# A change to a kernel

A Trainium2 kernel in raw Bass. Each change is traced through the code before it is run; then its result is given, and at the end why.

## The inputs

The reference program's inputs, by name, type and shape:

~~~text
x: float32 [4, 512, 256]
ctx_1024: float32 [4, 512, 256]
g_xattn: float32 [2]
g_ffn: float32 [2]
L0_xattn_W_q: float32 [256, 256]
L0_xattn_W_k: float32 [256, 256]
L0_xattn_W_v: float32 [256, 256]
L0_xattn_W_o: float32 [256, 256]
L0_ffn_scores: float32 [1024, 8]
L0_ffn_expert_weights: float32 [1024, 2]
L0_ffn_expert_indices: int32 [1024, 2]
L0_ffn_w1: float32 [8, 256, 1024]
L0_ffn_w2: float32 [8, 1024, 256]
L0_ffn_bias: float32 [256]
L1_xattn_Wq: float32 [256, 256]
L1_xattn_bq: float32 [256]
L1_xattn_Wk: float32 [256, 256]
L1_xattn_bk: float32 [256]
L1_xattn_Wv: float32 [256, 256]
L1_xattn_bv: float32 [256]
L1_xattn_Wo: float32 [256, 256]
L1_xattn_bo: float32 [256]
L1_ffn_w_gate: float32 [768, 256]
L1_ffn_w_up: float32 [768, 256]
L1_ffn_w_down: float32 [256, 768]
~~~

## The kernel

This version passes the check below. Parts that the changes do not touch are left out, as marked.

~~~python
from contextlib import ExitStack
import numpy as np
import concourse.bass as bass
from concourse import mybir
F32 = mybir.dt.float32
BF16 = mybir.dt.bfloat16
I32 = mybir.dt.int32
I16 = mybir.dt.int16
U16 = mybir.dt.uint16
U32 = mybir.dt.uint32
ALU = mybir.AluOpType
ACT = mybir.ActivationFunctionType
AX = mybir.AxisListType
P = 128
D = 256
KC = D // P
B, S = 4, 512
NT = B * S // P
TB = S // P
H, DK = 16, 16
G = 4
NG = H // G
E = 8
FF = 1024
FC = FF // P
ROUTED = 8
TOPK = 2
SLOT_TILES = ROUTED * TOPK + E - 1
QF = 768
QC = QF // P
BLOCK = 32
EPS = 1e-5
PARTS = 3
# ... lines 34 to 46 left out
def build_program(nc, io, out):
    with ExitStack() as ctx:
        def sb(name, shape, dt=F32):
            return ctx.enter_context(nc.sbuf_tensor(name, shape, dt))
        def sem(name):
            return ctx.enter_context(nc.semaphore(name))
        PS = ctx.enter_context(nc.psum_tensor("PS", [P, 8, 512], F32))
        BIG = sb("BIG", [P, 32768])
        KSt = sb("KSt", [P, 4 * G * S], BF16)
        Pt = sb("Pt", [P, 4096])
        X = sb("X", [P, NT, D])
# ... lines 58 to 69 left out
        mv = sb("mv", [P, NT, 2])
# ... lines 71 to 74 left out
        rstd = sb("rstd", [P, NT])
        guess = sb("guess", [P, NT], I32)
        shift = sb("shift", [P, NT])
# ... lines 78 to 92 left out
        before = sb("before", [P, ROUTED, E])
# ... lines 94 to 122 left out
        XNT = BIG[:, at:at + 1024].rearrange("p (c t) -> p c t", c=KC); at += 1024
        PT = BIG[:, at:at + 3072].bitcast(BF16).rearrange("p (j r t) -> p j r t", j=4, r=PARTS); at += 3072
        VB = BIG[:, at:at + TB * H * (DK + 1)].rearrange("p (t h d) -> p t h d", t=TB, h=H); at += TB * H * (DK + 1)
        RB = BIG[:, at:at + 1024].rearrange("p (j t) -> p j t", j=2); at += 1024
# ... lines 127 to 132 left out
        XN = Pt[:, :].rearrange("p (i n) -> p i n", i=NT)
# ... lines 134 to 145 left out
        awk_in = sem("awk_in")
# ... lines 147 to 159 left out
        xn_ready = sem("xn_ready")
# ... lines 161 to 163 left out
        qk_done = sem("qk_done")
        hi_done = sem("hi_done")
        r_done = sem("r_done")
        mid_done = sem("mid_done")
        lo_done = sem("lo_done")
        part_out = [sem(f"part_out{j}") for j in range(4)]
        v_done = sem("v_done")
        v_taken = sem("v_taken")
# ... lines 172 to 188 left out
        pv_zero = sem("pv_zero")
# ... lines 190 to 196 left out
        gp_consts = sem("gp_consts")
        ones_rows = sem("ones_rows")
# ... lines 199 to 204 stand in the diff
        ranks = sem("ranks")
        routed = sem("routed")
# ... lines 207 to 218 left out
        ht_ready = sem("ht_ready")
# ... lines 220 to 222 left out
        gathered = [sem(f"gathered{i}") for i in range(ROUTED)]
        combined = sem("combined")
# ... lines 225 to 279 left out
        PV = bank(6)
        RING = [bank(4), bank(5), bank(7)]
        TURNED_MAX = RING[0]
        TURNED_OUT = RING[1]
        LAST_MAX = RING[2]
        LAST_OUT = RING[2]
        def ring(i):
# ... lines 287 to 299 stand in the diff
            return bank((4 if kind == "q" and p < 2 else 2) + c)
        def context(layer, p):
            b = ORDER[layer][p]
            return CT_NEXT if layer and p == 0 else CT[:, :, b * S:(b + 1) * S]
        def weight(layer, which):
            return AW_NEXT[:, (which - 1) * KC:which * KC, :] if layer and which else AW[:, which * KC:(which + 1) * KC, :]
        def normed(layer, p):
            return XN_REST[p] if layer and p < 2 else XN[:, TB * ORDER[layer][p]:TB * ORDER[layer][p] + TB, :]
        linked = [0]
        def link(eng, ins):
            linked[0] += 1
            ins.then_inc(dve_link, 1)
            eng.wait_ge(dve_link, linked[0])
        def wait(eng, s, value):
            if not isinstance(value, int) or value > 0:
                eng.wait_ge(s, value)
# ... lines 316 to 356 left out
        FFN_A, FFN_B = range(0, 10), range(10, NT)
        FFN_PARTS = {"ffn_a": FFN_A, "ffn_b": FFN_B}
        ACT_B = range(13, NT)
        def x_tiles(some):
# ... lines 361 to 370 stand in the diff
        def norm_cols(name):
            part = FFN_PARTS.get(name, NORM_TILES[name])
            return slice(part[0], part[-1] + 1)
        assert B * TB == NT and ROUTED == 2 * TB
# ... lines 375 to 378 left out
        def load_weight(eng, layer, which, done):
            eng.dma_start(weight(layer, which), io["attn_w"][layer, which].rearrange("(c p) n -> p c n", p=P)).then_inc(done, 16)
        def load_context(eng, layer, p):
            b = ORDER[layer][p]
            eng.dma_start(context(layer, p),
# ... lines 384 to 388 left out
        @block.sync
        def _(sp):
# ... lines 391 to 397 stand in the diff
                                     PT[half * G * DK:(half + 1) * G * DK, j, :, :]).then_inc(part_out[j], 16)
            def store_values(layer, p):
                sp.wait_ge(v_taken, 2 * (B * layer + p + 1))
                sp.dma_start(v_dram[layer, p], VB[:, :, :, :]).then_inc(v_out, 16)
            def load_ones():
                sp.dma_start(KS[ROWS:ROWS + PARTS, :, :, :], ones_dram).then_inc(ones_back, 16)
            def prep(layer):
                n0 = B * layer
                store_parts(layer, "k", 0)
                store_values(layer, 0)
                if layer == 0:
                    sp.wait_ge(ones_kept, 16)
                    load_ones()
                store_parts(layer, "k", 1)
# ... lines 412 to 436 stand in the diff
                    load_quantised()
            def load_quantised():
# ... lines 439 to 445 left out
            def load_stack(layer, b, g):
                for first, k in RUNS:
                    dst = slice(first * DK, (first + k) * DK)
                    for stack, which, parts in ((QS, 0, slice(0, k)), (KS, 1, slice(PARTS - k, PARTS))):
                        run = qk_dram[layer, which, b, g, parts].rearrange("r (d h) t -> (r d) (h t)", h=G)
                        sp.dma_start(stack[dst, g, :, :].rearrange("p h t -> p (h t)"), run).then_inc(q_stack[g], 16)
# ... lines 452 to 459 stand in the diff
                        s = NG * n + g
                        if not last:
                            sp.wait_ge(st_done, 8 * (s + 1))
                            load_stack(layer, n + 1 - B * layer, g)
                            sp.wait_ge(pv_done, 4 * (s + 1))
                            load_v(layer, n + 1 - B * layer, g)
                over_batches(sp, layer, batch)
# ... lines 467 to 472 stand in the diff
            load_weight(sp, 0, 0, awq_in)
            load_x(2)
# ... lines 475 to 533 left out
        def _(gp):
# ... lines 535 to 541 left out
            gp.iota(tile_no[:, :], pattern=[[1, SLOT_TILES + 1]], base=0, channel_multiplier=0).then_inc(gp_consts, 1)
# ... lines 543 to 551 left out
            def gather(i):
                for k in range(TOPK):
# ... lines 554 to 589 stand in the diff
                gp.wait_ge(max_taken, 16 * (s + 1))
                wait(gp, max_turned, s)
                gp.tensor_tensor(MP[:, :, 0, :], MX[:, q, :, :], zero, ALU.subtract).then_inc(max_link, 1)
                gp.wait_ge(max_link, 3 * s + 1)
                gp.tensor_tensor(MD[:, :, :], MX[:, q, :, :], MP[:, :, 0, :], ALU.subtract).then_inc(max_link, 1)
                gp.wait_ge(max_link, 3 * s + 2)
                gp.tensor_tensor(MP[:, :, 1, :], MD[:, :, :], zero, ALU.subtract).then_inc(max_link, 1)
                gp.wait_ge(max_link, 3 * s + 3)
                gp.tensor_tensor(MP[:, :, 2, :], MD[:, :, :], MP[:, :, 1, :], ALU.subtract).then_inc(max_parts, 1)
# ... lines 599 to 608 left out
            def load_experts(n, g, first, last):
                if last:
                    load_w2(gp, g, w2_in)
                elif not first:
# ... lines 613 to 620 stand in the diff
                    gp.dma_start(xs_dram.rearrange("(t p) n -> p t n", p=P),
                                 zrow[:, :].unsqueeze(1).to_broadcast([P, SLOT_TILES + 1, D])).then_inc(zeroed, 16)
# ... lines 623 to 627 left out
            for i in range(ROUTED):
                gp.wait_ge(xn_ready, NORM_BASE["moe0"] + i + 1)
# ... lines 630 to 634 left out
            for i in range(NT):
                if i == 0:
                    gp.wait_ge(x_upd, NT)
                gp.tensor_tensor(X[:, i, :], X[:, i, :], bias_row[:, :], ALU.add).then_inc(biased, 1)
            gp.wait_ge(h_done, 2 * SLOT_TILES)
# ... lines 640 to 643 left out
            def add_bias(n, g, first, last):
                for i in range(TB * g, TB * g + TB) if first else ():
                    gp.tensor_tensor(X[:, i, :], X[:, i, :], bias_row[:, :], ALU.add).then_inc(biased, 1)
            attention(1, add_bias)
            steps = 0
            for k in range(3):
# ... lines 650 to 652 left out
                scale = ws[:, k, 1, 0:nb].unsqueeze(2).to_broadcast([P, nb, BLOCK])
                gp.tensor_tensor(wb, wb, factor, ALU.mult).then_inc(qw_step, 1)
                for first, op0, second, op1 in ((MAGIC, ALU.add, 1.0, ALU.mult),
                                                (MAGIC + 7.0, ALU.min, MAGIC - 8.0, ALU.max),
                                                (-MAGIC, ALU.add, 1.0, ALU.mult)):
# ... lines 658 to 660 left out
                steps += 1
                gp.wait_ge(qw_step, steps)
# ... lines 663 to 669 stand in the diff
            load_biases(act, 0)
            load_context(act, 0, 2)
            load_context(act, 0, 3)
            def norm(name):
# ... lines 674 to 718 stand in the diff
                wait(act, ot_turned, s - 1)
                act.activation(OT[:, q, :], PV, ACT.Copy).then_inc(ot_ready, 1)
            def copy_max(n, g, turned):
                act.wait_ge(max_turned, NG * n + g + 1)
                wait(act, max_rows[(g + 2) % NG], 16 * (n + g // 2))
                act.activation(MR[:, g % 2, :], turned[0:PARTS * G, 0:S // 2].bitcast(BF16),
                               ACT.Copy).then_inc(max_copied, 1)
            def load_max_rows(n, g):
                act.wait_ge(max_copied, NG * n + g + 1)
                act.dma_start(QS[ROWS:ROWS + PARTS, g, :, :], MR[:, g % 2, :]).then_inc(max_rows[g], 16)
            def attention(layer):
                copy_max(B * layer, 0, TURNED_MAX)
                load_max_rows(B * layer, 0)
                def batch(n, first, last):
                    for g in range(NG):
                        s = NG * n + g
                        for kc in range(TB):
                            u = 4 * s + kc
                            for half in range(2):
                                act.wait_ge(st_done, 2 * u + half + 1)
                                wait(act, pv_done, u - 1)
                                act.activation(PP[:, 2 * (kc % 2) + half, :, :].rearrange("p h t -> p (h t)"),
                                               ST[half], ACT.Exp, scale=DK ** -0.5).then_inc(exp_done, 1)
# ... lines 742 to 769 left out
            def expert_tile(m, q, t):
# ... lines 771 to 773 left out
                act.activation(M["ys"][:, q, :], bank(4 + q)[:, 0:D], ACT.Copy).then_inc(ys_ready, 1)
# ... lines 775 to 783 left out
            with act.Fori(1, (SLOT_TILES - 3) // 2) as m:
                for q in range(2):
                    act.wait_ge(ys_out[q], 16 * m)
                    expert_tile(m, q, None)
# ... lines 788 to 795 stand in the diff
            def write_norm(some):
                for i in some:
                    t = x_tile(1, i)
                    act.activation(XF[:, t, :], X[:, t, :], ACT.Identity, scale=rstd[:, i:i + 1],
                                   bias=shift[:, i:i + 1]).then_inc(xf_act, 1)
            def copy_nx(p):
                b = ORDER[1][p]
                for c in range(KC):
                    act.wait_ge(nx_turned, KC * p + c + 1)
                    act.activation(Q["xt"][:, c, b * S:(b + 1) * S], bank(p % 2 * 2 + c), ACT.Copy).then_inc(nxt_ready, 1)
# ... lines 806 to 816 left out
            for p in range(B):
                b = ORDER[1][p]
                for c in range(KC):
                    ap = Q["xt"][:, c, b * S:(b + 1) * S]
                    act.activation(ap, ap, ACT.Identity, scale=sc[:, F_X:F_X + 1],
                                   bias=magic[:, 0:1]).then_inc(q_magic, 1)
# ... lines 823 to 836 left out
            def scale_up(some):
                for i in some:
                    act.wait_ge(scales, 3)
                    wait(act, prod_done, PIECES + 1 + i - UPS + 1 if i >= UPS else 0)
                    act.activation(ups_piece(i), piece(Q["up"], i) if i < PIECES - 1 else pair_banks(i), ACT.Copy,
                                   scale=sc[:, F_U:F_U + 1]).then_inc(up_int, 1)
            act.wait_ge(scales, 2)
            for i in range(PIECES + 2):
# ... lines 845 to 847 left out
                if i > 0:
                    act.wait_ge(gate_int, i)
                    wait(act, sig_round, i - SIGS)
                    act.activation(sig_piece(i - 1), whole_piece(i - 1), ACT.Sigmoid,
                                   scale=sc[:, S_G:S_G + 1]).then_inc(sig_done, 1)
# ... lines 853 to 856 left out
            for i in range(PIECES):
                wait(act, prod_done, PIECES + 1 + i - SIGS + 1 if i >= SIGS else 0)
                act.activation(whole_piece(i + SIGS), piece(Q["gate"], i), ACT.Copy,
                               scale=sc[:, F_2:F_2 + 1]).then_inc(gate_scaled, 1)
                scale_up(range(UP_EARLY + i, min(UP_EARLY + i + 1, PIECES)))
            act.wait_ge(scales, 5)
            for i in range(NT):
                act.activation(tokens(i), tokens(i), ACT.Identity, scale=sc[:, F_O:F_O + 1],
                               bias=magic[:, 0:1]).then_inc(o_scaled, 1)
        @block.vector
        def _(dve):
# ... lines 868 to 911 left out
            def norm_stats(tiles, name):
                for i in tiles:
                    if name in ("first0", "first1") and i % TB == 0:
                        dve.wait_ge(x_in[i // TB], 16)
                    last = dve.bn_stats(stats[:, i, :], X[:, i, :])
                return last
            def late_stats(some):
                for i in some:
                    last = dve.bn_stats(stats[:, i, :], X[:, x_tile(1, i), :])
                return last
            def norm(name, left=None):
                link(dve, norm_stats(NORM_TILES[name] if left is None else left, name))
                norm_var(name)
                link(dve, norm_rstd(name))
                for i in NORM_TILES[name]:
                    norm_write(XN, i, i).then_inc(xn_ready, 1)
            def norm_var(name):
                for i in FFN_PARTS.get(name, NORM_TILES[name]):
                    last = dve.bn_aggr(mv[:, i, :], stats[:, i, :])
                link(dve, last)
                cols = norm_cols(name)
                dve.tensor_scalar(ve[:, cols], mv[:, cols, 1], EPS, None, ALU.add).then_inc(ln_var, 1)
            def root_norm(name):
                cols = norm_cols(name)
                tiles = NORM_TILES[name]
                for i in tiles:
                    last = dve.bn_aggr(mv[:, i, :], stats[:, i, :])
                link(dve, last)
                link(dve, dve.tensor_scalar(ve[:, cols], mv[:, tiles[0]:tiles[-1] + 1, 1], EPS, None, ALU.add))
                link(dve, dve.tensor_scalar(guess[:, cols], ve[:, cols].bitcast(I32), 1, None, ALU.arith_shift_right))
                link(dve, dve.tensor_scalar(guess[:, cols], guess[:, cols], -1.0, ROOT_BITS, ALU.mult, ALU.add))
                root = guess[:, cols].bitcast(F32)
                for _ in range(3):
                    link(dve, dve.scalar_tensor_tensor(nw1[:, cols], root, -0.5, root, ALU.mult, ALU.mult))
                    link(dve, dve.tensor_tensor(nw2[:, cols], nw1[:, cols], ve[:, cols], ALU.mult))
                    link(dve, dve.scalar_tensor_tensor(rstd[:, cols], nw2[:, cols], 1.5, root, ALU.add, ALU.mult))
                    root = rstd[:, cols]
            def moe_writes(name):
                for i in NORM_TILES[name]:
                    dve.tensor_scalar(XN_MOE[:, i, :], X[:, i, :], mv[:, i, 0:1], rstd[:, i:i + 1],
                                      ALU.subtract, ALU.mult).then_inc(xn_ready, 1)
            def norm_rstd(name):
                cols = norm_cols(name)
                dve.wait_ge(ln_sd, NORM_NO[name] + 1)
                link(dve, dve.reciprocal(nw1[:, cols], sd[:, cols]))
                link(dve, dve.tensor_tensor(nw2[:, cols], ve[:, cols], nw1[:, cols], ALU.mult))
                link(dve, dve.tensor_tensor(nw1[:, cols], nw2[:, cols], sd[:, cols], ALU.add))
                link(dve, dve.tensor_scalar(nw2[:, cols], nw1[:, cols], 0.5, None, ALU.mult))
                return dve.reciprocal(rstd[:, cols], nw2[:, cols])
            def norm_shift(name):
                cols = norm_cols(name)
                link(dve, norm_rstd(name))
                dve.scalar_tensor_tensor(shift[:, cols], mv[:, cols, 0], -1.0, rstd[:, cols],
                                         ALU.mult, ALU.mult).then_inc(ln_rstd, 1)
            def norm_write(to, tile, i):
                return dve.tensor_scalar(to[:, tile, :], X[:, tile, :], mv[:, i, 0:1], rstd[:, i:i + 1],
                                         ALU.subtract, ALU.mult)
            def rest_of(layer, kind, p, c):
# ... lines 970 to 980 stand in the diff
                    dve.wait_ge(v_done, 2 * n + t2 + 1)
                    wait(dve, v_out, 16 * n)
                    for t in range(2):
                        last = dve.tensor_tensor(
                            VB[:, 2 * t2 + t, :, 0:DK],
                            bank(6 + t2)[:, t * D:t * D + D].rearrange("p (h d) -> p h d", h=H),
# ... lines 987 to 1061 stand in the diff
                    dve.wait_ge(max_done, 16 * (NG * n + g) + i + 1)
                    dve.tensor_reduce(MX[:, g % 2, i % TB, i // TB:i // TB + 1], ring(i), AX.X, ALU.max,
                                      negate=True).then_inc(max_taken, 1)
            def normalise(s, n, g, turned):
# ... lines 1066 to 1070 left out
                dve.tensor_tensor(to[:, :, g * G * DK:(g + 1) * G * DK].rearrange("p t (h d) -> p t h d", h=G),
                                  o[:, :, :, 0:DK], rden[:, :, :].unsqueeze(3).to_broadcast([P, TB, G, DK]),
                                  ALU.mult).then_inc(o_ready, 1)
# ... lines 1074 to 1099 left out
            def attention(layer):
                n0 = B * layer
# ... lines 1102 to 1151 left out
            dve.tensor_scalar(bias_row[:, :], bias_row[:, :], tg[:, 2:3], None, ALU.mult).then_inc(tg_bias, 1)
            tail(0)
            def turned(m, q):
                for half in range(2):
                    dve.wait_ge(ht_turned, 2 * (2 * m + q) + half + 1)
                    dve.tensor_copy(M["ht"][:, q, 4 * half:4 * half + 4, :].rearrange("p c n -> p (c n)"),
                                    bank(2 + half)).then_inc(ht_ready, 1)
# ... lines 1159 to 1164 left out
            def expert_tile(m, q, t):
                turned(m, q)
                if t is None or t + 2 < SLOT_TILES:
                    slots_turned(m, q, 2)
                if t == SLOT_TILES - 3:
# ... lines 1170 to 1176 stand in the diff
                elif t == SLOT_TILES - 1:
                    norm_writes("rest", 1, 0, NORM_TILES["rest"])
            over_tiles(dve, expert_tile)
            def combine(i):
                dve.wait_ge(gathered[i], 16 * TOPK)
                y0, y1 = M["got"][:, 0, i, :], M["got"][:, 1, i, :]
                link(dve, dve.scalar_tensor_tensor(X[:, i, :], y0, ewt[:, i, 0:1], X[:, i, :], ALU.mult, ALU.add))
                dve.scalar_tensor_tensor(X[:, i, :], y1, ewt[:, i, 1:2], X[:, i, :],
                                         ALU.mult, ALU.add).then_inc(combined, 1)
# ... lines 1186 to 1320 left out
        def _(pe):
# ... lines 1322 to 1329 left out
            def prep(layer):
                n0 = B * layer
                pe.wait_ge(awk_in, 16 * (layer + 1))
# ... lines 1333 to 1339 left out
                project_keys(layer, 1)
                project_values(layer, 1)
                turn_x(layer, 0)
# ... lines 1343 to 1345 left out
                project_keys(layer, 2)
                project_values(layer, 2)
# ... lines 1348 to 1379 stand in the diff
                if layer:
                    pe.wait_ge(gelu_done, 2 * SLOT_TILES)
                else:
                    pe.wait_ge(ranks_taken, 1)
                wait(pe, xnt_evac, KC * n)
                for c in range(KC):
                    for t in range(TB):
# ... lines 1387 to 1402 stand in the diff
                elif kc == 0 and p == 2:
                    pe.wait_ge(r_done, made(layer, "k", 3, c) + 1)
                elif kc == 0 and p > 0:
                    pe.wait_ge(r_done, made(layer, "q", p - 1, c) + 1)
                if c == 0:
                    pe.wait_ge(xnt_evac, KC * (B * layer + p) + kc + 1)
                mm = pe.matmul(qk_bank("q", p, c), weight(layer, 0)[:, kc, c * P:(c + 1) * P], XNT[:, kc, :],
                               start=(kc == 0), stop=(kc == KC - 1))
                if kc == KC - 1:
                    mm.then_inc(qk_done, 1)
# ... lines 1413 to 1416 left out
            def project_values(layer, p):
                n = B * layer + p
                for t in range(TB):
                    if p > 0:
                        pe.wait_ge(v_taken, 2 * (n - 1) + t // 2 + 1)
# ... lines 1422 to 1429 left out
            def max_scores(n, g, some, max_before=None, out_before=None):
                for i in some:
                    h, qc = i // TB, i % TB
                    if i == 0:
                        pe.wait_ge(q_stack[g], 96 * (n + 1))
                    if i == 8 and max_before is not None:
                        pe.wait_ge(max_copied, max_before + 1)
                    elif i == 14 and out_before is not None:
                        pe.wait_ge(o_ready, out_before + 1)
                    else:
                        wait(pe, max_taken, 16 * (NG * n + g) + ring_before(i))
                    pe.matmul(ring(i), QS[0:ROWS, g, h, qc * P:(qc + 1) * P], KS[0:ROWS, g, h, :],
                              start=True, stop=True).then_inc(max_done, 1)
            def turn_max(n, g, ahead, to):
                s = NG * n + g
                pe.wait_ge(max_parts, s + 1)
                if ahead is not None:
                    pe.wait_ge(max_taken, 16 * ahead + 4)
                for t in range(TB):
                    last = pe.transpose(to[0:PARTS * G, t * P // 2:(t + 1) * P // 2].bitcast(BF16),
                                        MP[:, t, :, :].rearrange("p r h -> p (r h)"), identb[:, :])
                last.then_inc(max_turned, 1)
# ... lines 1452 to 1480 left out
            def attention(layer):
                n0 = B * layer
# ... lines 1483 to 1694 left out
_NAMES = ("x", "ctx_t", "gates", "attn_w", "attn_bqk", "attn_bvo", "expert_indices", "expert_weights", "moe_bias", "w1", "w2",
# ... lines 1696 to 1721 left out
def kernel(**inputs):
# ... lines 1723 to 1726 left out
    io = {k: nc.dram_tensor(f"in_{k}", arrays[f"in_{k}"].shape, mybir.dt.from_np(arrays[f"in_{k}"].dtype),
                            kind="ExternalInput").ap() for k in _NAMES}
# ... lines 1729 to 1732 left out
~~~

## The check

Each version is built for the chip and then run in the instruction-level simulator with its race detector on. The run must end, and the outputs must be finite and agree with the reference within bounds. A version can fail by a data race, a semaphore race, a deadlock, NaN or inf, wrong values, a read of memory that it has not written, or a refusal by the build. The simulator fills memory that was never written with NaN and refuses most reads of bytes that still belong to an earlier tile. The race detector takes semaphore waits and drains, with what follows from them, as order. Queue order serves between TensorE's matmuls and transposes, except in the row-tile case below; on another engine it does not order a compute instruction's write after an earlier compute instruction's read, whatever the distance. It also counts as data races, when nothing orders them, two engines on one PSUM bank and 32-partition quadrant, reads included; two matmuls from different row tiles of one tiling mode into one bank and quadrant; and two Pool instructions in which different Q7 cores both read or both write the same 16 partitions, the cores being counted from each operand's start partition. A wait on an engine's compute instruction covers its earlier compute instructions. Most reads of SBUF or PSUM bytes last written under another tensor's name are refused, padding included.

## Change 1, to the kernel above

~~~diff
--- before.py
+++ after.py
@@ -199,6 +199,7 @@
         ones_kept = sem("ones_kept")
         ones_back = sem("ones_back")
         tg_bias = sem("tg_bias")
+        back_shift = sem("back_shift")
         gate_int = sem("gate_int")
         o_int = sem("o_int")
         onehots = sem("onehots")
@@ -287,13 +288,15 @@
             return RING[(i + (i >= 6) + (i >= 12)) % 3]
         def ring_before(i):
             return i - 1 if i in (6, 7, 12, 13) else i - 2
-        def part_of(j, r):
-            return PT[:, j, PARTS - 1 - r if j < 2 else r, :]
         MADE = {("k", 0): 0, ("k", 1): 1, ("q", 0): 2, ("k", 2): 3, ("q", 1): 4, ("k", 3): 5, ("q", 2): 6, ("q", 3): 7}
         def made(layer, kind, p, c):
             return KC * (2 * B * layer + MADE[kind, p]) + c
-        def slot(kind, c):
-            return c if kind == "k" else KC + c
+        def slot(kind, p, c):
+            return c if kind == "k" or p == B - 1 else KC + c
+        def landed(layer, kind, p):
+            return 32 * (((B + 1) * layer + (B if kind == "q" else p)) if slot(kind, p, 0) == 0 else (B - 1) * layer + p)
+        def part_of(kind, p, c, r):
+            return PT[:, slot(kind, p, c), PARTS - 1 - r if kind == "k" else r, :]
         def bias_of(kind, c):
             return BQK[:, c:c + 1] if kind == "q" else BQK[:, KC + c:KC + c + 1]
         def qk_bank(kind, p, c):
@@ -361,10 +364,9 @@
             return [x_tile(1, i) for i in some]
         def x_tile(layer, i):
             return TB * ORDER[layer][i // TB] + i % TB
-        NORMS = [("first0", range(2 * TB)), ("first1", range(2 * TB, NT)), ("moe0", range(TB)), ("moe1", range(TB, ROUTED)), ("rest", range(ROUTED, NT)), ("back0", range(TB)),
-                 ("back1", range(TB, ROUTED)), ("ffn_a", x_tiles(FFN_A)), ("ffn_b", x_tiles(FFN_B))]
-        MOE_NORMS = ("moe0", "moe1")
-        NORM_NO = {name: k for k, name in enumerate(name for name, _ in NORMS if name not in MOE_NORMS)}
+        NORMS = [("first0", range(2 * TB)), ("first1", range(2 * TB, NT)), ("moe0", range(TB)), ("moe1", range(TB, ROUTED)), ("rest", range(ROUTED, NT)), ("back", range(ROUTED)),
+                 ("ffn_a", x_tiles(FFN_A)), ("ffn_b", x_tiles(FFN_B))]
+        NORM_NO = {"ffn_a": 0, "ffn_b": 1}
         NORM_TILES = dict(NORMS)
         NORM_BASE = {name: sum(len(t) for _, t in NORMS[:k]) for k, (name, _) in enumerate(NORMS)}
         NORMS_BEFORE_FFN = NORM_BASE["ffn_a"]
@@ -391,7 +393,7 @@
             def store_parts(layer, kind, p):
                 which = 0 if kind == "q" else 1
                 for c in range(KC):
-                    j = slot(kind, c)
+                    j = slot(kind, p, c)
                     sp.wait_ge(lo_done, made(layer, kind, p, c) + 1)
                     for half in range(2):
                         sp.dma_start(qk_dram[layer, which, p, 2 * c + half].rearrange("r p t -> p r t"),
@@ -412,25 +414,26 @@
                 store_values(layer, 1)
                 store_parts(layer, "q", 0)
                 store_parts(layer, "k", 2)
-                for j in range(4):
-                    sp.wait_ge(part_out[j], 32 * (n0 + 1))
+                for c in range(KC):
+                    sp.wait_ge(part_out[slot("k", 0, c)], landed(layer, "k", 1))
+                    sp.wait_ge(part_out[slot("q", 0, c)], landed(layer, "q", 1))
                 load_stack(layer, 0, 0)
                 store_values(layer, 2)
                 load_stack(layer, 0, 1)
                 store_parts(layer, "q", 1)
+                store_values(layer, 3)
+                if layer:
+                    load_ones()
+                load_stack(layer, 0, 2)
+                store_parts(layer, "k", 3)
+                load_stack(layer, 0, 3)
                 sp.wait_ge(v_out, 16 * (n0 + 1))
                 if layer:
                     sp.wait_ge(tr_done, KC * (n0 + 2))
                 load_v(layer, 0, 0)
                 load_v(layer, 0, 1)
-                store_parts(layer, "k", 3)
-                store_values(layer, 3)
-                if layer:
-                    load_ones()
-                load_stack(layer, 0, 2)
+                store_parts(layer, "q", 2)
                 load_v(layer, 0, 2)
-                store_parts(layer, "q", 2)
-                load_stack(layer, 0, 3)
                 load_v(layer, 0, 3)
                 store_parts(layer, "q", 3)
                 if layer:
@@ -452,8 +455,9 @@
             def load_v(layer, b, g):
                 sp.dma_start(VS[:, g], v_dram[layer, b, :, :, G * g:G * g + G, :]).then_inc(v_stack[g], 16)
             def attention(layer):
-                for j in range(4):
-                    sp.wait_ge(part_out[j], 32 * B * (layer + 1))
+                for c in range(KC):
+                    sp.wait_ge(part_out[c], 32 * (B + 1) * (layer + 1))
+                    sp.wait_ge(part_out[KC + c], 32 * (B - 1) * (layer + 1))
                 sp.wait_ge(v_out, 16 * B * (layer + 1))
                 def batch(n, first, last):
                     for g in range(NG):
@@ -467,6 +471,7 @@
             def load_x(b):
                 sp.dma_start(X[:, TB * b:TB * b + TB, :],
                              io["x"][b].rearrange("(i p) n -> p i n", p=P)).then_inc(x_in[b], 16)
+            load_weight(sp, 0, 1, awk_in)
             sp.dma_start(idx[:, :, :], io["expert_indices"].rearrange("(i p) k -> p i k", p=P)).then_inc(idx_in, 16)
             load_x(0)
             load_x(1)
@@ -554,36 +559,29 @@
                     gp.indirect_dma_start(out=M["got"][:, k, i, :], out_offset=None, in_=ys_dram[0:SLOT_TILES * P, :],
                                           in_offset=bass.IndirectOffsetOnAxis(ap=pos_i[:, k, i:i + 1], axis=0),
                                           ).then_inc(gathered[i], 16)
-            def low_part(layer, kind, p):
-                for c in range(KC):
-                    j = slot(kind, c)
-                    gp.wait_ge(mid_done, made(layer, kind, p, c) + 1)
-                    gp.tensor_tensor(part_of(j, 2), RB[:, c, :], part_of(j, 1), ALU.subtract).then_inc(lo_done, 1)
+            def low_part(layer, kind, p, c):
+                gp.wait_ge(mid_done, made(layer, kind, p, c) + 1)
+                gp.tensor_tensor(part_of(kind, p, c, 2), RB[:, c, :], part_of(kind, p, c, 1), ALU.subtract).then_inc(lo_done, 1)
+            def low_parts(layer, kind, p):
+                low_part(layer, kind, p, 0)
+                low_part(layer, kind, p, 1)
             def prep(layer):
-                low_part(layer, "k", 0)
-                if layer:
+                if layer == 0:
+                    low_parts(0, "k", 0)
+                    low_parts(0, "k", 1)
+                    low_parts(0, "q", 0)
+                else:
                     gp.wait_ge(ys_out[0], 16 * ((SLOT_TILES + 1) // 2))
                     gp.wait_ge(ys_out[1], 16 * (SLOT_TILES // 2))
-                    gather(0)
-                    gather(1)
-                low_part(layer, "k", 1)
-                if layer:
-                    gather(2)
-                    gather(3)
-                low_part(layer, "q", 0)
-                low_part(layer, "k", 2)
-                if layer:
-                    gather(4)
-                    gather(5)
-                low_part(layer, "q", 1)
-                if layer:
-                    gather(6)
-                low_part(layer, "k", 3)
-                if layer:
-                    gather(7)
-                low_part(layer, "q", 2)
+                    for i in range(ROUTED):
+                        gather(i)
+                low_parts(layer, "k", 2)
+                low_parts(layer, "q", 1)
+                low_parts(layer, "k", 3)
+                low_part(layer, "q", 2, 0)
                 split_max(B * layer, 0)
-                low_part(layer, "q", 3)
+                low_part(layer, "q", 2, 1)
+                low_parts(layer, "q", 3)
             def split_max(n, g):
                 zero = zrow[:, 0:TB * G].rearrange("p (t h) -> p t h", t=TB)
                 s, q = NG * n + g, g % 2
@@ -613,8 +611,9 @@
                     load_w1(NG * (n - 1) + g)
                 elif g == 2:
                     gp.wait_ge(ab_in, AB_IN[0])
-                    for j in range(4):
-                        gp.wait_ge(part_out[j], 32 * B)
+                    for c in range(KC):
+                        gp.wait_ge(part_out[c], 32 * (B + 1))
+                        gp.wait_ge(part_out[KC + c], 32 * (B - 1))
                     gp.wait_ge(v_out, 16 * B)
                     gp.wait_ge(qk_done, 4 * B)
                 elif g == 1:
@@ -663,7 +662,6 @@
                 gp.tensor_tensor(wb, wb, scale, ALU.mult).then_inc(qw_ready, 1)
         @block.scalar
         def _(act):
-            load_weight(act, 0, 1, awk_in)
             load_context(act, 0, 0)
             load_weight(act, 0, 2, awv_in)
             load_context(act, 0, 1)
@@ -674,45 +672,55 @@
                 act.wait_ge(ln_var, NORM_NO[name] + 1)
                 cols = norm_cols(name)
                 act.activation(sd[:, cols], ve[:, cols], ACT.Sqrt).then_inc(ln_sd, 1)
-            def high_parts(layer, kind, p):
-                for c in range(KC):
-                    act.wait_ge(qk_done, made(layer, kind, p, c) + 1)
-                    wait(act, part_out[slot(kind, c)], 32 * (B * layer + p))
-                    act.activation(part_of(slot(kind, c), 0), qk_bank(kind, p, c), ACT.Identity,
-                                   bias=bias_of(kind, c)).then_inc(hi_done, 1)
-                for c in range(KC):
-                    act.wait_ge(r_done, made(layer, kind, p, c) + 1)
-                    act.activation(part_of(slot(kind, c), 1), RB[:, c, :], ACT.Copy).then_inc(mid_done, 1)
+            def high_part(layer, kind, p, c):
+                act.wait_ge(qk_done, made(layer, kind, p, c) + 1)
+                wait(act, part_out[slot(kind, p, c)], landed(layer, kind, p))
+                act.activation(part_of(kind, p, c, 0), qk_bank(kind, p, c), ACT.Identity,
+                               bias=bias_of(kind, c)).then_inc(hi_done, 1)
+            def middle_part(layer, kind, p, c):
+                act.wait_ge(r_done, made(layer, kind, p, c) + 1)
+                act.activation(part_of(kind, p, c, 1), RB[:, c, :], ACT.Copy).then_inc(mid_done, 1)
+            def two_parts(layer, kind, p):
+                high_part(layer, kind, p, 0)
+                high_part(layer, kind, p, 1)
+                middle_part(layer, kind, p, 0)
+                middle_part(layer, kind, p, 1)
             def copy_xnt(layer, p):
                 for c in range(KC):
                     act.wait_ge(tr_done, KC * (B * layer + p) + c + 1)
                     if p > 0:
                         act.wait_ge(qk_done, made(layer, "q", p - 1, KC - 1) + 1)
                     act.activation(XNT[:, c, :], bank(c), ACT.Copy).then_inc(xnt_evac, 1)
+            def write_back():
+                act.wait_ge(back_shift, 1)
+                for i in NORM_TILES["back"]:
+                    act.activation(XN[:, i, :], X[:, i, :], ACT.Identity, scale=rstd[:, i:i + 1],
+                                   bias=shift[:, i:i + 1]).then_inc(xn_ready, 1)
             def prep(layer):
                 act.wait_ge(ab_in, AB_IN[layer])
-                high_parts(layer, "k", 0)
+                two_parts(layer, "k", 0)
+                two_parts(layer, "k", 1)
+                copy_xnt(layer, 0)
+                two_parts(layer, "q", 0)
                 if layer == 0:
-                    norm("first0")
-                high_parts(layer, "k", 1)
-                copy_xnt(layer, 0)
-                high_parts(layer, "q", 0)
-                if layer == 0:
-                    norm("first1")
                     act.wait_ge(gates_in, 16)
                     act.activation(tg[:, :], gates[:, :], ACT.Tanh).then_inc(tg_ready, 1)
-                high_parts(layer, "k", 2)
+                two_parts(layer, "k", 2)
                 copy_xnt(layer, 1)
-                high_parts(layer, "q", 1)
+                two_parts(layer, "q", 1)
                 if layer:
-                    norm("back0")
-                high_parts(layer, "k", 3)
+                    write_back()
+                high_part(layer, "k", 3, 0)
+                high_part(layer, "k", 3, 1)
+                middle_part(layer, "k", 3, 0)
                 copy_xnt(layer, 2)
-                high_parts(layer, "q", 2)
-                if layer:
-                    norm("back1")
+                middle_part(layer, "k", 3, 1)
+                high_part(layer, "q", 2, 0)
+                high_part(layer, "q", 2, 1)
+                middle_part(layer, "q", 2, 0)
                 copy_xnt(layer, 3)
-                high_parts(layer, "q", 3)
+                middle_part(layer, "q", 2, 1)
+                two_parts(layer, "q", 3)
                 act.activation(table[:, :], zrow[:, 0:1], ACT.Exp)
             def copy_out(s, q):
                 act.wait_ge(pv_done, 4 * (s + 1))
@@ -788,8 +796,6 @@
             for t in range(SLOT_TILES - 3, SLOT_TILES):
                 act.wait_ge(ys_out[t % 2], 16 * (t // 2))
                 expert_tile(t // 2, t % 2, t)
-                if t == SLOT_TILES - 2:
-                    norm("rest")
             prep(1)
             attention(1)
             tail(1)
@@ -970,11 +976,16 @@
                 at = made(layer, kind, p, c)
                 dve.wait_ge(hi_done, at + 1)
                 wait(dve, lo_done, at - 1)
-                dve.scalar_tensor_tensor(RB[:, c, :], qk_bank(kind, p, c), bias_of(kind, c), part_of(slot(kind, c), 0),
+                dve.scalar_tensor_tensor(RB[:, c, :], qk_bank(kind, p, c), bias_of(kind, c), part_of(kind, p, c, 0),
                                          ALU.add, ALU.subtract).then_inc(r_done, 1)
             def rests(layer, kind, p):
                 rest_of(layer, kind, p, 0)
                 rest_of(layer, kind, p, 1)
+            def low_parts(layer, kind, p):
+                for c in range(KC):
+                    dve.wait_ge(mid_done, made(layer, kind, p, c) + 1)
+                    dve.tensor_tensor(part_of(kind, p, c, 2), RB[:, c, :], part_of(kind, p, c, 1),
+                                      ALU.subtract).then_inc(lo_done, 1)
             def take_values(layer, p):
                 n = B * layer + p
                 for t2 in range(2):
@@ -987,75 +998,71 @@
                             BV[:, :].rearrange("p (h d) -> p h d", h=H), ALU.add)
                     last.then_inc(v_taken, 1)
             def norm_writes(name, layer, p, tiles):
-                link(dve, norm_rstd(name))
                 for i in tiles:
                     dve.tensor_scalar(normed(layer, p + (i - tiles[0]) // TB)[:, (i - tiles[0]) % TB, :], X[:, i, :],
                                       mv[:, i, 0:1], rstd[:, i:i + 1], ALU.subtract, ALU.mult).then_inc(xn_ready, 1)
+            def first_maxima(layer):
+                n0 = B * layer
+                dve.wait_ge(v_taken, 2 * (n0 + B))
+                dve.memset(PV, 0.0).then_inc(pv_zero, 1)
+                maxima(n0, 0, range(6))
+                rest_of(layer, "k", 3, 0)
+                maxima(n0, 0, range(6, 10))
+                rest_of(layer, "k", 3, 1)
+                maxima(n0, 0, range(10, 14))
+                rest_of(layer, "q", 2, 0)
+                maxima(n0, 0, range(14, 16))
+                maxima(n0, 1, range(2))
+                rest_of(layer, "q", 2, 1)
+                maxima(n0, 1, range(2, 8))
+                rest_of(layer, "q", 3, 0)
+                maxima(n0, 1, range(8, 11))
+                rest_of(layer, "q", 3, 1)
+                maxima(n0, 1, range(11, 16))
             def prep_first():
                 rests(0, "k", 0)
-                norm_var("first0")
+                root_norm("first0")
                 route_ranks()
                 take_values(0, 0)
                 norm_writes("first0", 0, 0, NORM_TILES["first0"])
                 rests(0, "k", 1)
                 take_values(0, 1)
                 link(dve, norm_stats(NORM_TILES["first1"], "first1"))
-                norm_var("first1")
                 rests(0, "q", 0)
+                root_norm("first1")
                 rests(0, "k", 2)
                 take_values(0, 2)
                 norm_writes("first1", 0, 2, NORM_TILES["first1"])
                 rests(0, "q", 1)
-                rests(0, "k", 3)
                 take_values(0, 3)
-                dve.wait_ge(v_taken, 8)
-                dve.memset(PV, 0.0).then_inc(pv_zero, 1)
-                maxima(0, 0, range(6))
-                rest_of(0, "q", 2, 0)
-                maxima(0, 0, range(6, 10))
-                rest_of(0, "q", 2, 1)
-                maxima(0, 0, range(10, 16))
-                rest_of(0, "q", 3, 0)
-                maxima(0, 1, range(4))
-                rest_of(0, "q", 3, 1)
-                maxima(0, 1, range(4, 16))
+                first_maxima(0)
             def prep_second():
                 rests(1, "k", 0)
                 take_values(1, 0)
+                low_parts(1, "k", 0)
+                combine(0)
                 rests(1, "k", 1)
+                combine(1)
                 take_values(1, 1)
-                rests(1, "q", 0)
-                rests(1, "k", 2)
-                take_values(1, 2)
-                combine(0)
-                combine(1)
-                rests(1, "q", 1)
+                low_parts(1, "k", 1)
                 combine(2)
                 combine(3)
-                dve.wait_ge(combined, TB)
-                link(dve, norm_stats(NORM_TILES["back0"], "back0"))
-                norm_var("back0")
-                rests(1, "k", 3)
-                norm_writes("back0", 1, 2, NORM_TILES["back0"])
+                rests(1, "q", 0)
+                low_parts(1, "q", 0)
+                combine(4)
+                combine(5)
+                rests(1, "k", 2)
+                combine(6)
+                take_values(1, 2)
+                combine(7)
+                dve.wait_ge(combined, ROUTED)
+                link(dve, norm_stats(NORM_TILES["back"], "back"))
+                rests(1, "q", 1)
+                root_norm("back")
+                dve.scalar_tensor_tensor(shift[:, 0:ROUTED], mv[:, 0:ROUTED, 0], -1.0, rstd[:, 0:ROUTED],
+                                         ALU.mult, ALU.mult).then_inc(back_shift, 1)
                 take_values(1, 3)
-                dve.wait_ge(v_taken, 16)
-                dve.memset(PV, 0.0).then_inc(pv_zero, 1)
-                maxima(B, 0, range(6))
-                rest_of(1, "q", 2, 0)
-                maxima(B, 0, range(6, 8))
-                for i in range(TB, ROUTED):
-                    combine(i)
-                dve.wait_ge(combined, ROUTED)
-                link(dve, norm_stats(NORM_TILES["back1"], "back1"))
-                norm_var("back1")
-                maxima(B, 0, range(8, 10))
-                rest_of(1, "q", 2, 1)
-                norm_writes("back1", 1, 3, NORM_TILES["back1"])
-                maxima(B, 0, range(10, 16))
-                rest_of(1, "q", 3, 0)
-                maxima(B, 1, range(4))
-                rest_of(1, "q", 3, 1)
-                maxima(B, 1, range(4, 16))
+                first_maxima(1)
             def maxima(n, g, some):
                 wait(dve, max_parts, NG * n + g - 1)
                 for i in some:
@@ -1170,7 +1177,7 @@
                     dve.wait_ge(biased, NT)
                     link(dve, norm_stats(NORM_TILES["rest"], "rest"))
                 elif t == SLOT_TILES - 2:
-                    norm_var("rest")
+                    root_norm("rest")
                     dve.wait_ge(ab_in, AB_IN[1])
                     dve.tensor_scalar(bias_row[:, :], TGBO[:, :], tg[:, 1:2], None, ALU.mult).then_inc(tg_bias, 1)
                     link(dve, dve.tensor_scalar(ewt[:, :, :], ew[:, :, :], tg[:, 2:3], None, ALU.mult))
@@ -1348,32 +1355,38 @@
                 turn_x(layer, 1)
                 project_queries(layer, 1)
                 pe.wait_ge(ct_in[ORDER[layer][3]], 16 * (layer + 1))
-                project_keys(layer, 3)
                 project_values(layer, 3)
-                turn_x(layer, 2)
                 pe.wait_ge(r_done, made(layer, "q", 1, KC - 1) + 1)
                 pe.wait_ge(v_taken, 2 * (n0 + B))
                 max_scores(n0, 0, range(2))
+                key_step(layer, 3, 0, 0)
+                max_scores(n0, 0, range(2, 4))
+                key_step(layer, 3, 0, 1)
+                max_scores(n0, 0, range(4, 6))
+                key_step(layer, 3, 1, 0)
+                max_scores(n0, 0, range(6, 8))
+                key_step(layer, 3, 1, 1)
+                turn_x(layer, 2)
+                max_scores(n0, 0, range(8, 10))
                 project_step(layer, 2, 0, 0)
-                max_scores(n0, 0, range(2, 4))
+                max_scores(n0, 0, range(10, 12))
                 project_step(layer, 2, 0, 1)
-                max_scores(n0, 0, range(4, 6))
+                max_scores(n0, 0, range(12, 14))
                 project_step(layer, 2, 1, 0)
-                max_scores(n0, 0, range(6, 8))
+                max_scores(n0, 0, range(14, 16))
                 project_step(layer, 2, 1, 1)
-                max_scores(n0, 0, range(8, 10))
+                max_scores(n0, 1, range(2))
                 turn_x(layer, 3)
-                max_scores(n0, 0, range(10, 12))
+                max_scores(n0, 1, range(2, 4))
                 project_step(layer, 3, 0, 0)
-                max_scores(n0, 0, range(12, 14))
+                max_scores(n0, 1, range(4, 6))
                 project_step(layer, 3, 0, 1)
-                max_scores(n0, 0, range(14, 16))
+                turn_max(n0, 0, NG * n0 + 1, TURNED_MAX)
+                max_scores(n0, 1, range(6, 8), NG * n0)
                 project_step(layer, 3, 1, 0)
-                max_scores(n0, 1, range(2))
+                max_scores(n0, 1, range(8, 10), NG * n0)
                 project_step(layer, 3, 1, 1)
-                max_scores(n0, 1, range(2, 6))
-                turn_max(n0, 0, NG * n0 + 1, TURNED_MAX)
-                max_scores(n0, 1, range(6, 16), NG * n0)
+                max_scores(n0, 1, range(10, 16))
             def turn_x(layer, p):
                 n = B * layer + p
                 pe.wait_ge(xn_ready, NORM_BASE["rest" if layer else "first0"] + TB * (p + 1))
@@ -1387,16 +1400,19 @@
                         last = pe.transpose(bank(c)[:, t * P:(t + 1) * P], normed(layer, p)[:, t, c * P:(c + 1) * P],
                                             identf[:, :])
                     last.then_inc(tr_done, 1)
+            def key_step(layer, p, c, kc):
+                if kc == 0 and p > 0:
+                    pe.wait_ge(r_done, made(layer, "k", p - 1, c) + 1)
+                elif kc == 0 and layer:
+                    pe.wait_ge(ht_ready, 2 * SLOT_TILES)
+                mm = pe.matmul(qk_bank("k", p, c), weight(layer, 1)[:, kc, c * P:(c + 1) * P],
+                               context(layer, p)[:, kc, :], start=(kc == 0), stop=(kc == KC - 1))
+                if kc == KC - 1:
+                    mm.then_inc(qk_done, 1)
             def project_keys(layer, p):
                 for c in range(KC):
-                    if p > 0:
-                        pe.wait_ge(r_done, made(layer, "k", p - 1, c) + 1)
-                    elif layer:
-                        pe.wait_ge(ht_ready, 2 * SLOT_TILES)
                     for kc in range(KC):
-                        last = pe.matmul(qk_bank("k", p, c), weight(layer, 1)[:, kc, c * P:(c + 1) * P],
-                                         context(layer, p)[:, kc, :], start=(kc == 0), stop=(kc == KC - 1))
-                    last.then_inc(qk_done, 1)
+                        key_step(layer, p, c, kc)
             def project_step(layer, p, c, kc):
                 if kc == 0 and p == 0 and layer:
                     pe.wait_ge(ys_ready, SLOT_TILES)
~~~

### Trace

1. The diff, hunk by hunk.
   - New semaphore `back_shift`.
   - `slot`, `part_of` and new `landed`: the last q part uses PT slots 0 and 1.
   - `NORMS` merges back0/back1 into "back"; `NORM_NO` keeps ffn_a and ffn_b.
   - SP: stores and loads in `prep` reordered; part_out waits recounted; awk load moved from ACT to SP.
   - Pool: `low_part` split per c; layer 1 k0, k1, q0 go to DVE; gathers all come first; `load_experts` waits recounted.
   - ACT: `high_part`/`middle_part` split, norms dropped, `write_back` added.
   - DVE: `low_parts`, `first_maxima`, `root_norm` for first0, first1, rest and back.
   - PE: `key_step`; k3, q2, q3 steps, `turn_max` and score matmuls interleaved anew.

2. Could part_out counts be wrong? Slot 0 receives k0, k1, k2, k3, q3, each 2 DMAs of 16 = 32, so 160 per layer. Slot 2 receives q0, q1, q2: 96. `landed(0,"k",3)` = 96, `landed(0,"q",3)` = 128, `landed(1,"k",0)` = 160, `landed(0,"q",2)` = 64. `attention` waits 32·5 and 32·3. Each store follows a high part that waited for the previous landing, so the multiples of 32 cannot be met by a later store. The counts agree.

3. Is lo_done, now raised by two engines, ordered? In layer 1 DVE raises indices 16 to 21 and Pool raises 22 on. Pool's first waits `mid_done` 23, which follows `r_done` 23, issued on DVE behind its own lo instructions; a wait on an engine's compute instruction covers its earlier compute instructions. DVE's first follows ACT's high part, which waited part_out 160, so q3 had been stored after lo_done 16. That closes it.

4. Does `write_back` read X, rstd and shift after their writers? `act.wait_ge(back_shift, 1)` waits for a DVE instruction behind the combines, and the last step of `root_norm` is linked. Pool's later `add_bias` writes X after `mid_done` for k3, which ACT raises behind `write_back`. xn_ready passes 32 (DVE) then 33 to 40 (ACT), ordered by `back_shift`; `turn_x(1,3)` waits 24+16 = 40. Closed.

5. Do `root_norm` columns fit? "first1" and "rest" use 8:16 and "back" uses 0:8 of [P, 16] tiles; the links order each stage. `ln_var` is now raised only for ffn names, numbers 0 and 1, matching `NORM_NO`. `norm_writes` drops its link, but `root_norm` ends in one. Fine on the printed lines.

6. Does the PE order progress early in layer 0? Made indices: k2 = 6,7; q1 = 8,9; k3 = 10,11; q2 = 12,13; q3 = 14,15. After scores 0–1, `key_step(0,3,0,0)` waits r_done 7 and writes bank 2. The second step raises qk_done to 11. DVE takes maxima 0–5, then `rest_of(k,3,0)` needs hi_done 11; ACT's `high_part(k,3,0)` needs qk_done 11 and part_out[0] 96. Score 6 waits max_taken 5, score 7 waits 6, both met. qk_done 12 follows.

7. Middle: `project_step(0,2,0,0)` waits r_done 11 and xnt_evac 5. ACT reaches `copy_xnt(2)` after `middle_part(k,3,0)`, which needs r_done 11, already given. Score 12 waits max_taken 11; DVE takes through 13 before `rest_of(q,2,0)`. qk_done reaches 13 and then 14. `copy_xnt(3)` needs tr_done 8 and qk_done 14. No cycle here.

8. Last part of `prep` on PE, n0 = 0. `project_step(0,3,0,0)` and `(0,3,0,1)` raise qk_done to 15. `turn_max(0, 0, 1, TURNED_MAX)` waits max_parts 1 and max_taken 20. Pool's `split_max(0,0)` follows low q2 c0 and max_taken 16, so it comes. DVE takes group 1 tiles 0, 1, then 2 to 7, giving 20 after tile 3. The turn lands in RING[0] = bank 4, last read as tile 3. Then scores 6 and 7, then `project_step(0,3,1,0)`, kc = 0, with no increment of qk_done.

9. Next on PE is `max_scores(n0, 1, range(8, 10), NG * n0)`. Does tile 8 wait for something that needs later PE work? `if i == 8 and max_before is not None: pe.wait_ge(max_copied, max_before + 1)`: max_before is 0, which is not None, so the wait is `max_copied >= 1`. The qk_done increment for q3 c = 1 sits in `project_step(layer, 3, 1, 1)`, which is queued after these scores.

10. Who raises max_copied first? `copy_max(B * layer, 0, TURNED_MAX)`, the first line of ACT's `attention`. ACT's `prep` ends with `two_parts(layer, "q", 3)`, whose second call is `high_part(layer, "q", 3, 1)` with `act.wait_ge(qk_done, made(layer, kind, p, c) + 1)` = 16. ACT stands there with qk_done at 15. The Trainium skill gives ScalarE a strict FIFO, so `copy_max` cannot pass that wait.

11. Could PE pass its wait? The Trainium skill lets TensorE pull only weight loads ahead; matmuls stay in program order, so the fourth step stays behind score 8. Could another increment raise qk_done to 16? Indices 0 to 15 are each raised once, at kc = 1, and the sixteenth is exactly this step. Could another instruction raise max_copied in time? Every printed increment is in `copy_max`, called after `prep` on ACT. The removed lines had `project_step(layer, 3, 1, 1)` before `turn_max`, so the old order had no such loop. PE waits on ACT and ACT waits on PE: a cycle.

12. Remaining place: DVE `first_maxima` needs `rest_of(q,3,0)` after group 1 tile 7; hi_done 15 is available. It then waits on tile 8 and stalls with the others.

13. Weighing: the slot, lo_done and write_back changes close on waits. The PE/ACT cycle at group 1 tile 8 of layer 0 is met on every schedule, before any output. The forecast is a hang with PE at `max_copied >= 1` and ACT at `qk_done >= 16`.

Verdict before the run: it deadlocks (chance of passing: 3 in 100).

### Result

The version deadlocked.

~~~text
DeadlockException: Deadlock detected!
simulate(): machine quiescent with 30 timeline(s) still parked — deadlock:
  core 0 I-1505: parked on SemWait { wait: SyncWait { sync_type: semaphore, id: 126, ant_name: Some("qk_done"), wait_mode: sem_ge_imm, wait_value: Some(16), wait_reg: None }, receive_overhead_ns: 4 }
  core 0 I-151: parked on SemWait { wait: SyncWait { sync_type: semaphore, id: 130, ant_name: Some("lo_done"), wait_mode: sem_ge_imm, wait_value: Some(15), wait_reg: None }, receive_overhead_ns: 0 }
  core 0 I-3393: parked on SemWait { wait: SyncWait { sync_type: semaphore, id: 146, ant_name: Some("max_done"), wait_mode: sem_ge_imm, wait_value: Some(25), wait_reg: None }, receive_overhead_ns: 7 }
  core 0 I-5821: parked on SemWait { wait: SyncWait { sync_type: semaphore, id: 151, ant_name: Some("max_copied"), wait_mode: sem_ge_imm, wait_value: Some(1), wait_reg: None }, receive_overhead_ns: 29 }
[cut]
~~~

## Trying a fix

Steps 9 to 11 found it: PE I-5821 waits `max_copied` 1 ahead of the step raising `qk_done` 16, ACT's I-1505. DVE's I-3393, `max_done` 25, is tile 8: `rest_of(layer, "q", 3, 1)` behind it closes a second cycle through `middle_part`. Both must precede tile 8.

~~~diff
--- before.py
+++ after.py
@@ -1017,7 +1017,6 @@
                 maxima(n0, 1, range(2, 8))
                 rest_of(layer, "q", 3, 0)
-                maxima(n0, 1, range(8, 11))
                 rest_of(layer, "q", 3, 1)
-                maxima(n0, 1, range(11, 16))
+                maxima(n0, 1, range(8, 16))
             def prep_first():
                 rests(0, "k", 0)
@@ -1385,6 +1384,6 @@
                 max_scores(n0, 1, range(6, 8), NG * n0)
                 project_step(layer, 3, 1, 0)
+                project_step(layer, 3, 1, 1)
                 max_scores(n0, 1, range(8, 10), NG * n0)
-                project_step(layer, 3, 1, 1)
                 max_scores(n0, 1, range(10, 16))
             def turn_x(layer, p):
~~~

`qk_done` 16 now needs only `r_done` 14. DVE's last rest needs `hi_done` 16 and `lo_done` 14, neither behind tile 8, so ACT gets `r_done` 16 and reaches `copy_max`. No count or bank changes. The same helpers serve layer 1, with `max_copied` 17. The remaining risk is a fault hidden so far in layer 1, where `write_back`, the gathers and the reordered loads have not yet run and some aliases are left out. Chance of passing: 77 in 100.

The patched version failed with a data race.

~~~text
RaceCondition: Single-core race (core 0)
WRITE(KSt) without proper synchronization with prior op READ(KSt) which is PE instruction #1635, but this WRITE is only synchronized with PE instructions through #1632. The current op is SDMA packets on HWDGE queue of SP (qSPDynamicHW) engines 0,1,2 (#258 on engine 0).
Prior Instruction I-8342 :  PE Matmult wait:S[r_done]>=23 out=[dt.float32@PS_set+1024:[[4096, 128], [1, 512]]] in=[dt.float32@BIG_set+512:[[32768, 128], [1, 512]], dt.float32@KSt_set+3072:[[4096, 128], [1, 128]]] start_tensor_calc=True stop_tensor_calc=False tile_size=(128, 128) tile_position=(0, 0) 
[cut]
~~~

### A second try, on top of the first

The first fault is gone: the run reaches layer 1, where one it hid shows. `r_done` 23 is `made(1, "k", 2, 0) + 1`, so I-8342 is `key_step(1, 3, 0, 0)`, reading its weight in KSt's fourth quarter, at 3072 of 4096. The write uses three SP engines, which fits only `load_ones`: PARTS rows across all groups. It follows `store_values(1, 3)`, whose `v_taken` 16 covers PE through #1632, likely the last value matmul; two scores and then #1635 follow. The change put the key steps behind those scores and `load_ones` ahead of `store_parts(layer, "k", 3)`. The repair must order it after the last key step: that store waits for `lo_done` 28, which follows `qk_done` 28. `load_stack(layer, 0, 3)` already stands behind it. The message is cut after its first instruction.

~~~diff
--- before.py
+++ after.py
@@ -423,8 +423,8 @@
                 store_parts(layer, "q", 1)
                 store_values(layer, 3)
+                load_stack(layer, 0, 2)
+                store_parts(layer, "k", 3)
                 if layer:
                     load_ones()
-                load_stack(layer, 0, 2)
-                store_parts(layer, "k", 3)
                 load_stack(layer, 0, 3)
                 sp.wait_ge(v_out, 16 * (n0 + 1))
~~~

`lo_done` 28 reaches back through `mid_done`, `r_done` and `hi_done` to `qk_done` 28, behind all four key steps. The maxima matmuls read only rows below ROWS, so they do not need the ones, and no printed wait up to the store depends on `ones_back`; counts stay. The risk is what the race hid in layer 1: `load_stack(layer, 0, 2)` still precedes the key steps, and some aliases and the `ones_back` wait are left out. Chance of passing: 76 in 100.

The patched version passed the check.

The run confirms both patches together. The first patch alone ended the hang; neither of its two hunks was tested alone, and the patched version was not run on a chip. The hang and the race are cured by order. Given up are the scores between the last two q3 steps and the early `load_ones`. "needs only `r_done` 14" is false: the step also queues behind `turn_max`. "Both must precede tile 8" is too strong: an earlier `copy_max` would serve. KSt's aliases are left-out lines.

## Why change 1 failed

The deciding rule for the hang is from the code: a semaphore wait met in queue order cannot be satisfied by work that stands behind it. Before the change, `project_step(layer, 3, 1, 1)` stood before `turn_max`, and DVE took its last q3 rest before group 1 tile 4. The Trainium skill page on TensorE makes ScalarE strict FIFO and lets only weight loads pass matmuls, so a chip would hang too; that is not run.

The race has another rule, which the check enforces: a DMA write needs a chain of waits or drains that reaches the last earlier matmul reading those bytes. A wait on an earlier PE instruction does not cover later ones. Before the change, `project_keys(layer, 3)` ran ahead of the values, and `load_ones` stood behind both `store_parts(layer, "k", 3)` and `store_values(layer, 3)`.

The trace in hindsight. Steps 9 to 11 decided the first result: the two waits and the increment queued behind one of them all recount. Step 12 sees DVE stall at tile 8, but not that its q3 rest behind that tile would keep ACT from `copy_max` even with PE reordered.

Step 10 has one slip: "ACT's `prep` ends with `two_parts(layer, "q", 3)`". The last line of `prep` is the Exp `act.activation(table[:, :], ...)`, after that call; the cycle is unaffected.

Step 1 names the reordered loads on SP, but no step follows layer 1's `load_ones` against the key steps that now come later; the second run found that race.

Step 5 (the shapes of `nw1` and `nw2`) and step 11's count of `max_copied` increments rest partly on left-out lines. The first run did not reach the layer 1 closings in steps 3 and 4; the patched version leaves those lines as they are and passes in the simulator.

To carry over. When matmul steps on one queue are interleaved with instructions that wait on another engine, check for each wait that the other engine can reach the increment without something still queued behind the wait, down to a multi-step producer whose last step alone increments. When such steps move later, check also every write that relied on an earlier wait to cover their reads.
